# A change to a kernel

A Trainium2 kernel in raw Bass. Each change is traced through the code before it is run; then its result is given, and at the end why.

## The inputs

From the reference program:

~~~python
kernel_name = 'mk_prb_d1_jaxref_r8_0dc7c0'
_drawn_inputs = setup_inputs
def setup_inputs(seed: int=0):
    np.random.seed(seed)
    _w = jnp.asarray
    def _L0_attn_setup():
        import jax, jax.numpy as jnp
        import numpy as np
        HEADS = 16
        DIM_HEAD = 64
        RMS_EPS = 1e-12
        key = jax.random.key(seed)
        k1, k2, k3 = jax.random.split(key, 3)
        b, n, dim = (2, 256, 128)
        dim_inner = HEADS * DIM_HEAD
        x = jax.random.normal(k1, (b, n, dim), dtype=jnp.float32)
        gamma = jnp.ones((dim,), dtype=jnp.float32)
        w_qkv = jax.random.normal(k2, (dim, 3 * dim_inner), dtype=jnp.float32) * dim ** (-0.5)
        w_out = jax.random.normal(k3, (dim_inner, dim), dtype=jnp.float32) * dim_inner ** (-0.5)
        return {'x': x, 'gamma': gamma, 'w_qkv': w_qkv, 'w_out': w_out}
    _L0_attn_in = _L0_attn_setup()
    def _L0_ffn_setup():
        import jax, jax.numpy as jnp
        import numpy as np
        B, S, D, F, E = (2, 256, 128, 512, 8)
        LN_EPS = 1e-05
        def _layer_norm(x, gamma, beta):
            mu = jnp.mean(x, axis=-1, keepdims=True)
            var = jnp.mean(jnp.square(x - mu), axis=-1, keepdims=True)
            return (x - mu) * jax.lax.rsqrt(var + LN_EPS) * gamma + beta
        key = jax.random.key(seed)
        ks = jax.random.split(key, 8)
        def xavier(k, shape):
            fan_in, fan_out = (shape[-1], shape[-2])
            a = jnp.sqrt(6.0 / (fan_in + fan_out))
            return jax.random.uniform(k, shape, jnp.float32, -a, a)
        return {'tgt': jax.random.normal(ks[0], (B, S, D), jnp.float32), 'Wr': xavier(ks[1], (E, D)), 'br': jnp.zeros((E,), jnp.float32), 'W1': xavier(ks[2], (E, F, D)), 'b1': jnp.zeros((E, F), jnp.float32), 'W2': xavier(ks[3], (E, D, F)), 'b2': jnp.zeros((E, D), jnp.float32), 'gamma': jnp.ones((D,), jnp.float32), 'beta': jnp.zeros((D,), jnp.float32)}
    _L0_ffn_in = _L0_ffn_setup()
    _d = {'L0_attn_x': _L0_attn_in['x'], 'L0_attn_gamma': _L0_attn_in['gamma'], 'L0_attn_w_qkv': _L0_attn_in['w_qkv'], 'L0_attn_w_out': _L0_attn_in['w_out'], 'L0_ffn_Wr': _L0_ffn_in['Wr'], 'L0_ffn_br': _L0_ffn_in['br'], 'L0_ffn_W1': _L0_ffn_in['W1'], 'L0_ffn_b1': _L0_ffn_in['b1'], 'L0_ffn_W2': _L0_ffn_in['W2'], 'L0_ffn_b2': _L0_ffn_in['b2'], 'L0_ffn_gamma': _L0_ffn_in['gamma'], 'L0_ffn_beta': _L0_ffn_in['beta']}
    _x0 = _d['L0_attn_x']
    _d['L0_attn_x'] = jax.random.normal(jax.random.fold_in(jax.random.key(seed), 1), (4, 1024, 128), dtype=_x0.dtype)
    del _x0
    return _d
def setup_inputs(seed=0):
    import zlib
    import numpy as np
    out = dict(_drawn_inputs(seed))
    spreads = {'L0_attn_gamma': (1.0, 0.2),
     'L0_ffn_br': (0.0, 0.1),
     'L0_ffn_b1': (0.0, 0.1),
     'L0_ffn_b2': (0.0, 0.1),
     'L0_ffn_gamma': (1.0, 0.2),
     'L0_ffn_beta': (0.0, 0.1)}
    factors = {}
    for name, (base, spread) in spreads.items():
        noise = np.random.default_rng([zlib.crc32(name.encode()), seed]).standard_normal(out[name].shape)
        drawn = base * np.exp(spread * noise) if base else spread * noise
        out[name] = jnp.asarray(drawn.astype(out[name].dtype))
    for name, factor in factors.items():
        out[name] = (out[name] * factor).astype(out[name].dtype)
    return out
~~~

## The kernel

This version passes the check below. Parts that the changes do not touch are left out, as marked.

~~~python
from contextlib import ExitStack
import concourse.bass as bass
from concourse import mybir
ALU = mybir.AluOpType
ACT = mybir.ActivationFunctionType
AX_X = mybir.AxisListType.X
AX_XY = mybir.AxisListType.XY
F32 = mybir.dt.float32
F32R = mybir.dt.float32r
BF16 = mybir.dt.bfloat16
I32 = mybir.dt.int32
U32 = mybir.dt.uint32
P = 128
BANK = 512
LN_EPS = 1e-5
RMS_EPS = 1e-12
TINY = 1e-30
MASKED = -1e30
def attention_and_experts(nc, x, attn_gamma, w_qkv, w_out, w_router, b_router,
                          w1, b1, w2, b2, ffn_gamma, ffn_beta, out):
    BATCH, SEQ, D = x.shape
    EXPERTS, FF, _ = w1.shape
    HEAD = 64
    HEADS = w_out.shape[0] // HEAD
    PAIRS = HEADS // 2
    TILES = SEQ // P
    ALL_TILES = BATCH * TILES
    GROUP = BANK // P
    FT = FF // P
    SCALE = float(HEAD) ** -0.5
# ... lines 31 to 33 left out
    with ExitStack() as whole:
        def sb(ctx, name, shape, dt=F32):
            return ctx.enter_context(nc.sbuf_tensor(name, shape, dt))
        def ps(ctx, name, shape, dt=F32):
            return ctx.enter_context(nc.psum_tensor(name, shape, dt))
        def sem(name):
            return whole.enter_context(nc.semaphore(name))
        acc = sb(whole, "acc", [P, ALL_TILES, D])
# ... lines 42 to 51 left out
        REGIONS = 2
        RT = ALL_TILES // REGIONS
        REGION = 2 * RT + EXPERTS - 1
        SORTED = REGIONS * REGION
        sorted_x = nc.dram_tensor("sorted_x", [SORTED * P, D], F32).ap()
        sorted_y = nc.dram_tensor("sorted_y", [SORTED * P, D], F32).ap()
# ... lines 58 to 89 left out
        RSQRT_STEPS = 11
# ... lines 91 to 104 left out
        with ExitStack() as ph1:
            LOAD = 3
            RESULTS = 3
# ... lines 108 to 125 left out
            before = sb(ph1, "before", [P, EXPERTS, EXPERTS])
# ... lines 127 to 153 left out
            slot = sb(ph1, "slot", [P, RT, EXPERTS])
# ... lines 155 to 193 left out
            def freed(u):
                return u // 4 + 1
            UNROLL = 2 * LOAD
            FIRST = 3
            LOOPS = (SORTED - FIRST - 1) // UNROLL
# ... lines 199 to 620 left out
        wout_loaded = sem("wout_loaded")
        wqk_hi_done = sem("wqk_hi_done")
        wqk_split = sem("wqk_split")
        mask_zeroed = sem("mask_zeroed")
        attn_consts = sem("attn_consts")
# ... lines 626 to 632 left out
        p_split = sem("p_split")
# ... lines 634 to 636 left out
        scores_ready = sem("scores_ready")
        probs_ready = sem("probs_ready")
        pv_done = sem("pv_done")
        heads_out = [sem(f"heads_out{i}") for i in range(2)]
        recip_done = sem("recip_done")
        y_added = sem("y_added")
        stored = sem("stored")
        small2_loaded = sem("small2_loaded")
# ... lines 645 to 648 left out
        with ExitStack() as ph2:
# ... lines 650 to 653 left out
            v_hi = [sb(ph2, f"v_hi{i}", [P, TILES, 2, HEAD + 1], F32R) for i in range(2)]
            v_lo = [sb(ph2, f"v_lo{i}", [P, TILES, 2, HEAD], F32R) for i in range(2)]
            RING = 6
            probs = sb(ph2, "probs", [P, RING, BANK])
            p_hi = sb(ph2, "p_hi", [P, RING, BANK], F32R)
            p_lo = sb(ph2, "p_lo", [P, RING, BANK], F32R)
            heads = sb(ph2, "heads", [HEAD + 1, 2, SEQ])
            wqk_hi = sb(ph2, "wqk_hi", [P, 2, P], F32R)
            wqk_lo = sb(ph2, "wqk_lo", [P, 2, P], F32R)
            wo = sb(ph2, "wo", [HEAD + 1, 2, D + 1])
            ident16 = sb(ph2, "ident16", [P, P], BF16)
            later = sb(ph2, "later", [P, P], BF16)
            row_max = sb(ph2, "row_max", [P, 2, TILES])
            shift = sb(ph2, "shift", [GROUP, 2, P], F32R)
            rden = sb(ph2, "rden", [P, 2, 4])
            fgamma = sb(ph2, "fgamma", [P, D])
            fbeta = sb(ph2, "fbeta", [P, D])
            places = sb(ph2, "places", [P, 2 * GROUP], U32)
# ... lines 672 to 679 left out
            head_ps = ps(ph2, "head_ps", [P, SEQ])
# ... lines 681 to 683 left out
            LAST = [3, 11]
            CH = len(chunks)
            DIAG = [q0 == j * P for _, j, q0 in chunks]
            WIDTH = [(half + 1) * BANK - q0 for half, _, q0 in chunks]
            LAG = 4
            CONSTS = 7
            G = BATCH * 2
            max_parts = [(0, 0), (1, 1), (2, 0), (3, 1), (7, None), (6, None), (5, None), (4, None)]
            MAX_AT = [0, 1, 2, 3, 4, 6, 8, 10]
            PARTS = len(max_parts)
            BEFORE = [-1, -1, 0, 1, 3, 4, 5, 6]
            HALF_MAX = [3, PARTS - 1]
            assert CH % 2 == 0
            PROJECT_AT = [{0: 0, 1: 1, 3: 2, 5: 3}, {1: 4, 5: 5}]
            GATHER_AT = [(1, c) for c in (6, 7, 8, 9, 10, 11)] + [(2, c) for c in (1, 3, 5)]
            COMBINE_AT = [(g, c) for g in (3, 4, 5) for c in (0, 2, 3, 6, 7, 10, 11)][:10 + RSQRT_STEPS]
            COMBINE_STEPS = 11 + RSQRT_STEPS
            Y_AT = [6, 9, 10]
            y_units = [(0, 3), (3, 3), (6, 2)]
            CUT = 11
            MISC_KINDS = ("project", "shift", "y")
            TAKEN_LATER = {"project_lo": "project", "add": "y"}
            def beside(g, c, last):
                order, at = [], g * CH + c
                final = G if last else 2 * G
                if g < final:
                    order.append(("score", g, c))
                if g + 1 < final and c in MAX_AT:
                    order.append(("max", g + 1, MAX_AT.index(c)))
                if c in PROJECT_AT[g % 2] and (g // 2 + 1) * 2 < final:
                    order.append(("project", g // 2 + 1, PROJECT_AT[g % 2][c]))
                    order.append(("project_lo", *order[-1][1:]))
                if g and g < final and c in Y_AT:
                    order.append(("y", g - 1, Y_AT.index(c)))
                    order.append(("add", g - 1, Y_AT.index(c)))
                if g + 1 < final and c == 7:
                    order.append(("shift", g + 1, 0))
                if g < final and c == 1:
                    order.append(("shift", g, 1))
                if (g, c) in GATHER_AT:
                    order.append(("gather", GATHER_AT.index((g, c)), 0))
                if (g, c) in COMBINE_AT:
                    order.append(("combine", COMBINE_AT.index((g, c)), 0))
                if g == G - 3 and c == 10 and not last:
                    order.append(("weights", 0, 0))
                if at >= LAG:
                    order.append(("pv", (at - LAG) // CH, (at - LAG) % CH))
                return order
            def numbered(order, n):
                out_, place = [], {}
                for o in order:
                    if o[0] in MISC_KINDS:
                        place[o] = n
                        out_.append((*o, n))
                        n += 1
                    elif o[0] in TAKEN_LATER:
                        out_.append((*o, place[(TAKEN_LATER[o[0]], *o[1:])]))
                    else:
                        out_.append((*o, None))
                return out_
            def misc_units(order):
                return [o[:3] for o in order if o[0] in MISC_KINDS]
            before_loop = ([(kind, 0, n) for n in range(6) for kind in ("project", "project_lo")]
                           + [("max", 0, m) for m in range(PARTS)]
                           + [("shift", 0, 0)])
            for c in range(CUT):
                before_loop += beside(0, c, False)
            before_loop = numbered(before_loop, 0)
            first_units = misc_units(before_loop)
            MISC0 = len(first_units)
            def plan(last):
                order = []
                for at in range(CUT, G * CH + (LAG if last else CUT)):
                    order += beside(at // CH, at % CH, last)
                if last:
                    order += [(kind, G - 1, n) for n in range(len(y_units)) for kind in ("y", "add")]
                return numbered(order, MISC0)
            MISC = len(misc_units(plan(False)))
            assert MISC % 2 == 0
            def n_max(hp, g, m):
                return hp * (G * PARTS) + (g * PARTS + m)
            def n_chunk(hp, g, c):
                return hp * (G * CH) + (g * CH + c)
            def n_misc(hp, u):
                return hp * MISC + u
            def n_half(hp, g, half):
                return hp * (G * 2) + (g * 2 + half)
            def n_y(hp, g, n):
                return hp * (G * len(y_units)) + (g * len(y_units) + n)
            def n_batch(hp, p):
                return hp * BATCH + p
            def run(walk, eng):
                walk(0, before_loop, False)
                with eng.Fori(0, PAIRS - 1) as hp:
                    walk(hp, plan(False), False)
                walk(PAIRS - 1, plan(True), True)
            with nc.Block() as block:
                @block.sync
                def _(sp):
                    def out_weights(hp):
                        src = w_out.rearrange("(h s c) d -> c h s d", s=2, c=HEAD)
                        sp.dma_start(wo[0:HEAD, :, 0:D], src[:, bass.ds(hp, 1)].rearrange("c h s d -> c (h s) d")
                                     ).then_inc(wout_loaded, 16)
                    def copies(hp, p):
                        i = p % 2
                        sp.wait_ge(hi_done, n_batch(hp, p) * 8 + 8)
                        for s in range(2):
                            k_hi, q_hi = k_a[i][s][0:HEAD, :].bitcast(F32), q_a[i][s][0:HEAD, :].bitcast(F32)
                            sp.dma_start(k_a[i][s][HEAD:P, :].bitcast(F32), k_hi).then_inc(copies_done, 16)
                            sp.dma_start(q_b[i][s][0:HEAD, :].bitcast(F32), q_hi).then_inc(copies_done, 16)
                    sp.dma_start(fgamma[:], ffn_gamma.partition_broadcast(P)).then_inc(small2_loaded, 16)
                    sp.dma_start(fbeta[:], ffn_beta.partition_broadcast(P)).then_inc(small2_loaded, 16)
                    sp.wait_ge(attn_consts, 1)
                    out_weights(0)
                    def lay_shift(hp, g, half):
                        sp.wait_ge(shift_turned, n_half(hp, g, half) + 1)
                        row = q_b[g // 2 % 2][g % 2][HEAD:HEAD + 1, half * BANK:(half + 1) * BANK]
                        sp.dma_start(row.bitcast(F32).rearrange("o (t p) -> o t p", p=P),
                                     shift[:, half].bitcast(F32)).then_inc(shift_done[half], 16)
                    def walk(hp, order, last):
                        for o in order:
                            if o[0] == "shift":
                                lay_shift(hp, o[1], o[2])
                            if o[0] == "project" and o[2] == 3:
                                copies(hp, o[1])
                            if o[0] == "gather" and o[1] == 0:
                                sp.wait_ge(group_taken, hp + 1)
                                sp.dma_start(x_row[:], x_tiles[:, bass.ds(hp * GROUP, GROUP)]).then_inc(x_again, 16)
                            if o[0] == "project" and o[1] == BATCH - 1 and o[2] == 5 and not last:
                                sp.wait_ge(misc_ready, n_misc(hp, o[3]) + 1)
                                qkv_weights(sp, hp + 1)
                            if o[0] == "y" and o[1:3] == (G - 1, len(y_units) - 1) and not last:
                                sp.wait_ge(misc_ready, n_misc(hp, o[3]) + 1)
                                out_weights(hp + 1)
                        if last:
                            sp.wait_ge(comb_step, PAIRS * COMBINE_STEPS)
                            for p in range(BATCH):
                                sp.wait_ge(y_added, n_y(hp, 2 * p + 1, len(y_units) - 1) + 3)
                                sp.dma_start(out_tiles[:, p * TILES:(p + 1) * TILES],
                                             acc[:, p * TILES:(p + 1) * TILES]).then_inc(stored, 16)
                            sp.wait_ge(stored, 16 * BATCH)
                    run(walk, sp)
                @block.gpsimd
                def _(pool):
                    pool.memset(wo[:], 0.0).then_inc(mask_zeroed, 1)
                    for i in range(2):
                        pool.memset(v_hi[i][:, :, :, HEAD:HEAD + 1].bitcast(F32), 1.0).then_inc(mask_zeroed, 1)
                    pool.memset(later[:], 0.0).then_inc(mask_zeroed, 1)
                    pool.wait_ge(mask_zeroed, 4)
                    pool.memset(wo[HEAD:HEAD + 1, :, D:D + 1], 1.0).then_inc(attn_consts, 1)
                    n = 1
                    for i in range(2):
                        for s in range(2):
                            pool.wait_ge(attn_consts, n)
                            pool.memset(k_b[i][s][HEAD:HEAD + 1, :].bitcast(F32), 1.0).then_inc(attn_consts, 1)
                            n += 1
                    pool.wait_ge(attn_consts, n)
                    pool.tensor_copy(ident16[:], ident[:]).then_inc(attn_consts, 1)
                    pool.affine_select(out=later[:], in_=later[:], pattern=[[1, P]], compare_op=ALU.is_ge,
                                       fill=MASKED, base=0, channel_multiplier=-1).then_inc(attn_consts, 1)
                    pool.wait_ge(attn_consts, CONSTS)
                    def walk(hp, order, last):
                        for o in order:
                            if o[0] == "gather" and o[1]:
                                n = o[1] - 1
                                pool.wait_ge(group_taken, hp + 1)
                                pool.sem_inc(waited, 1)
                                pool.indirect_dma_start(
                                    two_y[:, n], None, sorted_y,
                                    bass.IndirectOffsetOnAxis(ap=places[:, n:n + 1], axis=0)).then_inc(gathered, 16)
                            if o[0] != "score":
                                continue
                            _, g, c, _ = o
                            slot = (g * CH + c) % RING
                            pool.wait_ge(probs_ready, n_chunk(hp, g, c) + 1 + 2)
                            w = WIDTH[c]
                            pool.tensor_tensor(p_lo[:, slot, 0:w], probs[:, slot, 0:w],
                                               p_hi[:, slot, 0:w].bitcast(F32),
                                               ALU.subtract).then_inc(p_split, 1)
                    run(walk, pool)
                @block.scalar
                def _(act):
                    act.sem_inc(probs_ready, 2)
                    act.sem_inc(heads_out[0], 1)
                    act.sem_inc(heads_out[1], 1)
                    def w_hi(hp):
                        act.wait_ge(qkv_loaded, hp * 16 + 16)
                        act.activation(wqk_hi[:], w_raw[:, 0:2], ACT.Copy).then_inc(wqk_hi_done, 1)
                    def project(hp, p, n, u):
                        i = p % 2
                        act.wait_ge(misc_ready, n_misc(hp, u) + 1)
                        src = misc_ps[u % 2]
                        if n < 4:
                            dst, cols = (q_a, k_a)[n // 2][i], slice(n % 2 * BANK, (n % 2 + 1) * BANK)
                            for s in range(2):
                                act.activation(dst[s][0:HEAD, cols], src[s * HEAD:(s + 1) * HEAD, :],
                                               ACT.Copy).then_inc(hi_done, 1)
                        else:
                            t = (n - 4) * GROUP
                            act.activation(v_hi[i][:, t:t + GROUP, :, 0:HEAD],
                                           src[:].rearrange("p (t s c) -> p t s c", s=2, c=HEAD),
                                           ACT.Copy).then_inc(v_hi_done, 1)
# ... lines 886 to 890 left out
                    def walk(hp, order, last):
                        for o in order:
                            kind, g, c, u = o
                            if kind == "score":
                                half, j, q0 = chunks[c]
                                width = (half + 1) * BANK - q0
                                act.wait_ge(scores_ready, n_chunk(hp, g, c) + 1)
                                act.wait_ge(pv_done, n_chunk(hp, g, c) + 1)
                                for p in (probs, p_hi):
                                    ins = act.activation(p[:, (g * CH + c) % RING, 0:width],
                                                         score_ps[(g * CH + c) % 2][:, 0:width], ACT.Exp,
                                                         scale=SCALE)
                                ins.then_inc(probs_ready, 1)
                            elif kind == "project":
                                project(hp, g, c, u)
                            elif kind == "weights":
                                w_hi(hp + 1)
                            elif kind == "shift":
                                shifts(hp, g, c, u)
                            elif kind == "pv" and c in LAST:
                                half = LAST.index(c)
                                cols = slice(half * BANK, (half + 1) * BANK)
                                act.wait_ge(pv_done, n_chunk(hp, g, c) + 1 + RING)
                                act.activation(heads[:, g % 2, cols], head_ps[0:HEAD + 1, cols],
                                               ACT.Copy).then_inc(heads_out[half], 1)
                    run(walk, act)
                @block.vector
                def _(dve):
                    def w_lo(hp):
                        dve.wait_ge(wqk_hi_done, hp + 1)
                        dve.tensor_tensor(wqk_lo[:], w_raw[:, 0:2], wqk_hi[:].bitcast(F32),
                                          ALU.subtract).then_inc(wqk_split, 1)
                    def project(hp, p, n, u):
                        i = p % 2
                        if n >= 4:
                            t = (n - 4) * GROUP
                            dve.wait_ge(v_hi_done, n_batch(hp, p) * 2 + (n - 3))
                            dve.tensor_tensor(v_lo[i][:, t:t + GROUP],
                                              misc_ps[u % 2][:].rearrange("p (t s c) -> p t s c", s=2, c=HEAD),
                                              v_hi[i][:, t:t + GROUP, :, 0:HEAD].bitcast(F32),
                                              ALU.subtract).then_inc(v_done, 1)
                            return
                        cols = slice(n % 2 * BANK, (n % 2 + 1) * BANK)
                        src = misc_ps[u % 2]
                        for s in range(2):
                            dve.wait_ge(hi_done, n_batch(hp, p) * 8 + (n * 2 + s + 1))
                            hi = (q_a, k_a)[n // 2][i][s][0:HEAD, cols].bitcast(F32)
                            lo = q_a[i][s][HEAD:P, cols] if n < 2 else k_b[i][s][0:HEAD, cols]
                            ins = dve.tensor_tensor(lo, src[s * HEAD:(s + 1) * HEAD, :], hi, ALU.subtract)
                        ins.then_inc(lo_done, 1)
# ... lines 941 to 948 left out
                    def combine(hp, part):
# ... lines 950 to 987 left out
                        else:
                            dve.tensor_tensor(x_row[:], x_row[:], fbeta[:].unsqueeze(1).broadcast_to(over),
                                              ALU.add).then_inc(comb_step, 1)
                            dve.wait_ge(comb_step, hp * COMBINE_STEPS + (part + 1))
                            ins = dve.tensor_tensor(acc[:, toks], acc[:, toks], x_row[:], ALU.add)
                        ins.then_inc(comb_step, 1)
                    def denominators(hp, g, n, u):
                        t0, tiles = y_units[n]
                        src = misc_ps[u % 2][:, 0:tiles * (D + 1)].rearrange("p (t d) -> p t d", t=tiles)
                        dve.wait_ge(misc_ready, n_misc(hp, u) + 1)
                        dve.reciprocal(rden[:, u % 2, 0:tiles], src[:, :, D]).then_inc(recip_done, 1)
                    def add_y(hp, g, n, u):
                        t0, tiles = y_units[n]
                        src = misc_ps[u % 2][:, 0:tiles * (D + 1)].rearrange("p (t d) -> p t d", t=tiles)
                        dve.wait_ge(recip_done, n_y(hp, g, n) + 1)
                        for t in range(tiles):
                            row = acc[:, g // 2 * TILES + t0 + t]
                            ins = dve.scalar_tensor_tensor(out=row, in0=src[:, t, 0:D], scalar=rden[:, u % 2, t:t + 1],
                                                           in1=row, op0=ALU.mult, op1=ALU.add)
                        ins.then_inc(y_added, 1)
                    dve.sem_inc(pv_done, RING)
                    dve.sem_inc(y_added, 2)
                    w_lo(0)
                    def walk(hp, order, last):
                        for o in order:
                            kind, g, c, u = o
                            if kind == "max":
                                maximum(hp, g, c)
                            elif kind == "project_lo":
                                project(hp, g, c, u)
                            elif kind == "weights":
                                w_lo(hp + 1)
                            elif kind == "y":
                                denominators(hp, g, c, u)
                            elif kind == "add":
                                add_y(hp, g, c, u)
                            elif kind == "gather" and g == 0:
                                dve.tensor_copy(places[:].rearrange("p (n q) -> p n q", n=2),
                                                slots[:, :, bass.ds(hp * GROUP, GROUP)]).then_inc(group_taken, 1)
                            elif kind == "combine":
                                combine(hp, g)
                    run(walk, dve)
                @block.tensor
                def _(pe):
                    def misc_read(hp, kind, g, n):
                        if kind == "project" and n < 4:
                            pe.wait_ge(lo_done, n_batch(hp, g) * 4 + (n + 1))
                        elif kind == "project":
                            pe.wait_ge(v_done, n_batch(hp, g) * 2 + (n - 3))
                        elif kind == "shift":
                            pe.wait_ge(shift_turned, n_half(hp, g, n) + 1)
                        else:
                            pe.wait_ge(y_added, n_y(hp, g, n) + 3)
                    def misc_bank(hp, u):
                        if u >= 2:
                            misc_read(hp, *units[u - 2])
                        if 0 <= u - MISC0 < 2:
                            kind, g, n = misc_units(plan(False))[u - MISC0 - 2]
                            misc_read(hp, kind, g - (BATCH if kind == "project" else G), n)
                        return misc_ps[u % 2]
                    def project(hp, p, n, u):
                        toks = (p % BATCH) * SEQ
                        dst = misc_bank(hp, u)
                        if n < 4:
                            w = n // 2
                            cols = slice(toks + n % 2 * BANK, toks + (n % 2 + 1) * BANK)
                            if n == 0:
                                pe.wait_ge(wqk_split, hp + (p // BATCH + 1))
                            pe.matmul(dst[:], wqk_hi[:, w], nT_hi[:, cols], start=True, stop=False)
                            pe.matmul(dst[:], wqk_hi[:, w], nT_lo[:, cols], start=False, stop=False)
                            ins = pe.matmul(dst[:], wqk_lo[:, w], nT_hi[:, cols], start=False, stop=True)
                        else:
                            for q in range(GROUP):
                                t0 = toks + ((n - 4) * GROUP + q) * P
                                ins = pe.matmul(dst[:, q * P:(q + 1) * P], nT[:, t0:t0 + P], w_raw[:, 2],
                                                start=True, stop=True)
                        ins.then_inc(misc_ready, 1)
# ... lines 1065 to 1091 left out
                    def score(hp, g, c):
# ... lines 1093 to 1097 left out
                        if g == 0 and c == 0:
                            pe.wait_ge(attn_consts, CONSTS)
                        if j == 0:
                            pe.wait_ge(shift_done[half], hp * (16 * G) + (16 * g + 16))
                        pe.matmul(dst, k_a[i][s][:, keys], q_a[i][s][:, qs], start=True, stop=False)
                        ins = pe.matmul(dst, k_b[i][s][:, keys], q_b[i][s][:, qs], start=False, stop=not DIAG[c])
                        if DIAG[c]:
                            ins = pe.matmul(dst[:, 0:P], ident16[:], later[:], start=False, stop=True)
                        ins.then_inc(scores_ready, 1)
                    def values(hp, g, c):
                        half, j, q0 = chunks[c]
                        i, s = g // 2 % 2, g % 2
                        width = (half + 1) * BANK - q0
                        pe.wait_ge(p_split, n_chunk(hp, g, c) + 1)
                        if j == 0:
                            pe.wait_ge(heads_out[half], hp * G + (g + 1))
                        if c == 0:
                            pe.wait_ge(v_done, n_batch(hp, g // 2) * 2 + 2)
                        slot, cols = (g * CH + c) % RING, slice(q0, (half + 1) * BANK)
                        pe.matmul(head_ps[0:HEAD + 1, cols], v_hi[i][:, j, s], p_hi[:, slot, 0:width],
                                  start=(j == 0), stop=False)
                        pe.matmul(head_ps[0:HEAD, cols], v_lo[i][:, j, s], p_hi[:, slot, 0:width],
                                  start=False, stop=False)
                        pe.matmul(head_ps[0:HEAD + 1, cols], v_hi[i][:, j, s], p_lo[:, slot, 0:width],
                                  start=False, stop=c in LAST).then_inc(pv_done, 1)
                    def project_out(hp, g, n, u):
                        t0, tiles = y_units[n]
                        dst = misc_bank(hp, u)
                        if n == 0:
                            pe.wait_ge(heads_out[0], hp * G + (g + 2))
                            pe.wait_ge(heads_out[1], hp * G + (g + 2))
                            if g == 0:
                                pe.wait_ge(wout_loaded, hp * 16 + 16)
                        for t in range(tiles):
                            q0 = (t0 + t) * P
                            ins = pe.matmul(dst[:, t * (D + 1):(t + 1) * (D + 1)], heads[:, g % 2, q0:q0 + P],
                                            wo[:, g % 2], start=True, stop=True)
                        ins.then_inc(misc_ready, 1)
                    units = []
                    def walk(hp, order, last):
                        units[:] = first_units + ([] if order is before_loop else misc_units(order))
                        for kind, g, c, u in order:
                            if kind == "score":
                                score(hp, g, c)
                            elif kind == "max":
                                max_scores_of(hp, g, c)
                            elif kind == "project":
                                project(hp, g, c, u)
                            elif kind == "shift":
                                shifts(hp, g, c, u)
                            elif kind == "pv":
                                values(hp, g, c)
                            elif kind == "y":
                                project_out(hp, g, c, u)
                    run(walk, pe)
_INS = ['L0_attn_x', 'L0_attn_gamma', 'L0_attn_w_qkv', 'L0_attn_w_out', 'L0_ffn_Wr', 'L0_ffn_br', 'L0_ffn_W1',
        'L0_ffn_b1', 'L0_ffn_W2', 'L0_ffn_b2', 'L0_ffn_gamma', 'L0_ffn_beta']
_OUTS = [((4, 1024, 128), 'float32')]
def kernel(**inputs):
# ... lines 1157 to 1162 left out
    for name in _INS:
        a = _np.ascontiguousarray(inputs[name])
        arrays[f"in_{name}_dram"] = a
        args.append(nc.dram_tensor(f"in_{name}_dram", a.shape, _mybir.dt.from_np(a.dtype), kind="ExternalInput").ap())
    for i, (shape, dtype) in enumerate(_OUTS):
        dt = _mybir.dt.from_np(_np.dtype(dtype))
        args.append(nc.dram_tensor(f"out_{i}_dram", shape, dt, kind="ExternalOutput").ap())
# ... lines 1170 to 1174 left out
~~~

## The check

Each version is built for the chip and then run in the instruction-level simulator with its race detector on. The run must end, and the outputs must be finite and agree with the reference within bounds. A version can fail by a data race, a semaphore race, a deadlock, NaN or inf, wrong values, a read of memory that it has not written, or a refusal by the build. The simulator fills memory that was never written with NaN and refuses most reads of bytes that still belong to an earlier tile.

## Change 1, to the kernel above

~~~diff
--- before.py
+++ after.py
@@ -637,8 +637,12 @@
         scores_ready = sem("scores_ready")
         probs_ready = sem("probs_ready")
         pv_done = sem("pv_done")
-        heads_out = [sem(f"heads_out{i}") for i in range(2)]
-        recip_done = sem("recip_done")
+        raw_out = sem("raw_out")
+        den_folded = [sem(f"den_folded{i}") for i in range(2)]
+        inverted = sem("inverted")
+        inv_stored = [sem(f"inv_stored{i}") for i in range(2)]
+        scale_spread = [sem(f"scale_spread{i}") for i in range(2)]
+        normalised = sem("normalised")
         y_added = sem("y_added")
         stored = sem("stored")
         small2_loaded = sem("small2_loaded")
@@ -654,18 +658,24 @@
             v_hi = [sb(ph2, f"v_hi{i}", [P, TILES, 2, HEAD + 1], F32R) for i in range(2)]
             v_lo = [sb(ph2, f"v_lo{i}", [P, TILES, 2, HEAD], F32R) for i in range(2)]
             RING = 6
-            probs = sb(ph2, "probs", [P, RING, BANK])
+            PROBS = 4
+            probs = sb(ph2, "probs", [P, PROBS, BANK])
             p_hi = sb(ph2, "p_hi", [P, RING, BANK], F32R)
             p_lo = sb(ph2, "p_lo", [P, RING, BANK], F32R)
-            heads = sb(ph2, "heads", [HEAD + 1, 2, SEQ])
+            raw = sb(ph2, "raw", [HEAD + 1, 2, BANK])
+            heads = sb(ph2, "heads", [P, 2, SEQ])
+            FOLD = 16
+            den = sb(ph2, "den", [FOLD, 2, BANK // FOLD])
+            inv = sb(ph2, "inv", [FOLD, 2, BANK // FOLD])
+            scale = sb(ph2, "scale", [HEAD, 2, BANK])
+            inv_rows = nc.dram_tensor("inv_rows", [2, BANK], F32).ap()
             wqk_hi = sb(ph2, "wqk_hi", [P, 2, P], F32R)
             wqk_lo = sb(ph2, "wqk_lo", [P, 2, P], F32R)
-            wo = sb(ph2, "wo", [HEAD + 1, 2, D + 1])
+            wo = sb(ph2, "wo", [P, D])
             ident16 = sb(ph2, "ident16", [P, P], BF16)
             later = sb(ph2, "later", [P, P], BF16)
             row_max = sb(ph2, "row_max", [P, 2, TILES])
             shift = sb(ph2, "shift", [GROUP, 2, P], F32R)
-            rden = sb(ph2, "rden", [P, 2, 4])
             fgamma = sb(ph2, "fgamma", [P, D])
             fbeta = sb(ph2, "fbeta", [P, D])
             places = sb(ph2, "places", [P, 2 * GROUP], U32)
@@ -686,7 +696,7 @@
             DIAG = [q0 == j * P for _, j, q0 in chunks]
             WIDTH = [(half + 1) * BANK - q0 for half, _, q0 in chunks]
             LAG = 4
-            CONSTS = 7
+            CONSTS = 6
             G = BATCH * 2
             max_parts = [(0, 0), (1, 1), (2, 0), (3, 1), (7, None), (6, None), (5, None), (4, None)]
             MAX_AT = [0, 1, 2, 3, 4, 6, 8, 10]
@@ -698,9 +708,8 @@
             GATHER_AT = [(1, c) for c in (6, 7, 8, 9, 10, 11)] + [(2, c) for c in (1, 3, 5)]
             COMBINE_AT = [(g, c) for g in (3, 4, 5) for c in (0, 2, 3, 6, 7, 10, 11)][:10 + RSQRT_STEPS]
             COMBINE_STEPS = 11 + RSQRT_STEPS
-            Y_AT = [6, 9, 10]
-            y_units = [(0, 3), (3, 3), (6, 2)]
-            CUT = 11
+            Y_AT = {(0, 6): 0, (1, 1): 1}
+            CUT = 14
             MISC_KINDS = ("project", "shift", "y")
             TAKEN_LATER = {"project_lo": "project", "add": "y"}
             def beside(g, c, last):
@@ -713,9 +722,13 @@
                 if c in PROJECT_AT[g % 2] and (g // 2 + 1) * 2 < final:
                     order.append(("project", g // 2 + 1, PROJECT_AT[g % 2][c]))
                     order.append(("project_lo", *order[-1][1:]))
-                if g and g < final and c in Y_AT:
-                    order.append(("y", g - 1, Y_AT.index(c)))
-                    order.append(("add", g - 1, Y_AT.index(c)))
+                if g >= 2 and g < final and (g % 2, c) in Y_AT:
+                    order.append(("y", g // 2 - 1, Y_AT[g % 2, c]))
+                    order.append(("add", g // 2 - 1, Y_AT[g % 2, c]))
+                if (at - 6) >= 0 and (at - 6) // CH < final and (at - 6) % CH in LAST:
+                    order.append(("invert", (at - 6) // CH, LAST.index((at - 6) % CH)))
+                if (at - 10) >= 0 and (at - 10) // CH < final and (at - 10) % CH in LAST:
+                    order.append(("normalise", (at - 10) // CH, LAST.index((at - 10) % CH)))
                 if g + 1 < final and c == 7:
                     order.append(("shift", g + 1, 0))
                 if g < final and c == 1:
@@ -747,16 +760,16 @@
                            + [("max", 0, m) for m in range(PARTS)]
                            + [("shift", 0, 0)])
             for c in range(CUT):
-                before_loop += beside(0, c, False)
+                before_loop += beside(c // CH, c % CH, False)
             before_loop = numbered(before_loop, 0)
             first_units = misc_units(before_loop)
             MISC0 = len(first_units)
             def plan(last):
                 order = []
-                for at in range(CUT, G * CH + (LAG if last else CUT)):
+                for at in range(CUT, G * CH + CUT):
                     order += beside(at // CH, at % CH, last)
                 if last:
-                    order += [(kind, G - 1, n) for n in range(len(y_units)) for kind in ("y", "add")]
+                    order += [(kind, BATCH - 1, n) for n in range(2) for kind in ("y", "add")]
                 return numbered(order, MISC0)
             MISC = len(misc_units(plan(False)))
             assert MISC % 2 == 0
@@ -768,8 +781,8 @@
                 return hp * MISC + u
             def n_half(hp, g, half):
                 return hp * (G * 2) + (g * 2 + half)
-            def n_y(hp, g, n):
-                return hp * (G * len(y_units)) + (g * len(y_units) + n)
+            def n_y(hp, p, n):
+                return hp * (BATCH * 2) + (p * 2 + n)
             def n_batch(hp, p):
                 return hp * BATCH + p
             def run(walk, eng):
@@ -781,9 +794,18 @@
                 @block.sync
                 def _(sp):
                     def out_weights(hp):
-                        src = w_out.rearrange("(h s c) d -> c h s d", s=2, c=HEAD)
-                        sp.dma_start(wo[0:HEAD, :, 0:D], src[:, bass.ds(hp, 1)].rearrange("c h s d -> c (h s) d")
-                                     ).then_inc(wout_loaded, 16)
+                        sp.dma_start(wo[:], w_out[bass.ds(hp * P, P), :]).then_inc(wout_loaded, 16)
+                    def fold_denominator(hp, g, half):
+                        sp.wait_ge(raw_out, n_half(hp, g, half) + 1)
+                        sp.dma_start(den[:, half], raw[HEAD:HEAD + 1, half].rearrange("o (f n) -> o f n", f=FOLD)
+                                     ).then_inc(den_folded[half], 16)
+                    def spread_inverse(hp, g, half):
+                        sp.wait_ge(inverted, n_half(hp, g, half) + 1)
+                        sp.dma_start(inv_rows[half].rearrange("(f n) -> f n", f=FOLD), inv[:, half]
+                                     ).then_inc(inv_stored[half], 16)
+                        sp.wait_ge(inv_stored[half], hp * (16 * G) + (16 * g + 16))
+                        sp.dma_start(scale[:, half], inv_rows[half].partition_broadcast(HEAD)
+                                     ).then_inc(scale_spread[half], 16)
                     def copies(hp, p):
                         i = p % 2
                         sp.wait_ge(hi_done, n_batch(hp, p) * 8 + 8)
@@ -793,7 +815,6 @@
                             sp.dma_start(q_b[i][s][0:HEAD, :].bitcast(F32), q_hi).then_inc(copies_done, 16)
                     sp.dma_start(fgamma[:], ffn_gamma.partition_broadcast(P)).then_inc(small2_loaded, 16)
                     sp.dma_start(fbeta[:], ffn_beta.partition_broadcast(P)).then_inc(small2_loaded, 16)
-                    sp.wait_ge(attn_consts, 1)
                     out_weights(0)
                     def lay_shift(hp, g, half):
                         sp.wait_ge(shift_turned, n_half(hp, g, half) + 1)
@@ -812,29 +833,30 @@
                             if o[0] == "project" and o[1] == BATCH - 1 and o[2] == 5 and not last:
                                 sp.wait_ge(misc_ready, n_misc(hp, o[3]) + 1)
                                 qkv_weights(sp, hp + 1)
-                            if o[0] == "y" and o[1:3] == (G - 1, len(y_units) - 1) and not last:
+                            if o[0] == "pv" and o[2] in LAST:
+                                fold_denominator(hp, o[1], LAST.index(o[2]))
+                            if o[0] == "invert":
+                                spread_inverse(hp, o[1], o[2])
+                            if o[0] == "y" and o[1:3] == (BATCH - 1, 1) and not last:
                                 sp.wait_ge(misc_ready, n_misc(hp, o[3]) + 1)
                                 out_weights(hp + 1)
                         if last:
                             sp.wait_ge(comb_step, PAIRS * COMBINE_STEPS)
                             for p in range(BATCH):
-                                sp.wait_ge(y_added, n_y(hp, 2 * p + 1, len(y_units) - 1) + 3)
+                                sp.wait_ge(y_added, n_y(hp, p, 1) + 3)
                                 sp.dma_start(out_tiles[:, p * TILES:(p + 1) * TILES],
                                              acc[:, p * TILES:(p + 1) * TILES]).then_inc(stored, 16)
                             sp.wait_ge(stored, 16 * BATCH)
                     run(walk, sp)
                 @block.gpsimd
                 def _(pool):
-                    pool.memset(wo[:], 0.0).then_inc(mask_zeroed, 1)
                     for i in range(2):
                         pool.memset(v_hi[i][:, :, :, HEAD:HEAD + 1].bitcast(F32), 1.0).then_inc(mask_zeroed, 1)
                     pool.memset(later[:], 0.0).then_inc(mask_zeroed, 1)
-                    pool.wait_ge(mask_zeroed, 4)
-                    pool.memset(wo[HEAD:HEAD + 1, :, D:D + 1], 1.0).then_inc(attn_consts, 1)
-                    n = 1
+                    pool.wait_ge(mask_zeroed, 3)
+                    n = 0
                     for i in range(2):
                         for s in range(2):
-                            pool.wait_ge(attn_consts, n)
                             pool.memset(k_b[i][s][HEAD:HEAD + 1, :].bitcast(F32), 1.0).then_inc(attn_consts, 1)
                             n += 1
                     pool.wait_ge(attn_consts, n)
@@ -857,15 +879,13 @@
                             slot = (g * CH + c) % RING
                             pool.wait_ge(probs_ready, n_chunk(hp, g, c) + 1 + 2)
                             w = WIDTH[c]
-                            pool.tensor_tensor(p_lo[:, slot, 0:w], probs[:, slot, 0:w],
+                            pool.tensor_tensor(p_lo[:, slot, 0:w], probs[:, (g * CH + c) % PROBS, 0:w],
                                                p_hi[:, slot, 0:w].bitcast(F32),
                                                ALU.subtract).then_inc(p_split, 1)
                     run(walk, pool)
                 @block.scalar
                 def _(act):
                     act.sem_inc(probs_ready, 2)
-                    act.sem_inc(heads_out[0], 1)
-                    act.sem_inc(heads_out[1], 1)
                     def w_hi(hp):
                         act.wait_ge(qkv_loaded, hp * 16 + 16)
                         act.activation(wqk_hi[:], w_raw[:, 0:2], ACT.Copy).then_inc(wqk_hi_done, 1)
@@ -896,8 +916,10 @@
                                 width = (half + 1) * BANK - q0
                                 act.wait_ge(scores_ready, n_chunk(hp, g, c) + 1)
                                 act.wait_ge(pv_done, n_chunk(hp, g, c) + 1)
-                                for p in (probs, p_hi):
-                                    ins = act.activation(p[:, (g * CH + c) % RING, 0:width],
+                                if order is not before_loop or g * CH + c >= PROBS:
+                                    act.wait_ge(p_split, n_chunk(hp, g, c) - PROBS + 1)
+                                for p, ring in ((probs, PROBS), (p_hi, RING)):
+                                    ins = act.activation(p[:, (g * CH + c) % ring, 0:width],
                                                          score_ps[(g * CH + c) % 2][:, 0:width], ACT.Exp,
                                                          scale=SCALE)
                                 ins.then_inc(probs_ready, 1)
@@ -911,8 +933,9 @@
                                 half = LAST.index(c)
                                 cols = slice(half * BANK, (half + 1) * BANK)
                                 act.wait_ge(pv_done, n_chunk(hp, g, c) + 1 + RING)
-                                act.activation(heads[:, g % 2, cols], head_ps[0:HEAD + 1, cols],
-                                               ACT.Copy).then_inc(heads_out[half], 1)
+                                act.wait_ge(normalised, n_half(hp, g, half) + 1)
+                                act.activation(raw[:, half], head_ps[0:HEAD + 1, cols],
+                                               ACT.Copy).then_inc(raw_out, 1)
                     run(walk, act)
                 @block.vector
                 def _(dve):
@@ -991,22 +1014,23 @@
                             dve.wait_ge(comb_step, hp * COMBINE_STEPS + (part + 1))
                             ins = dve.tensor_tensor(acc[:, toks], acc[:, toks], x_row[:], ALU.add)
                         ins.then_inc(comb_step, 1)
-                    def denominators(hp, g, n, u):
-                        t0, tiles = y_units[n]
-                        src = misc_ps[u % 2][:, 0:tiles * (D + 1)].rearrange("p (t d) -> p t d", t=tiles)
+                    def invert(hp, g, half):
+                        dve.wait_ge(den_folded[half], hp * (16 * G) + (16 * g + 16))
+                        dve.reciprocal(inv[:, half], den[:, half]).then_inc(inverted, 1)
+                    def normalise(hp, g, half):
+                        cols = slice(half * BANK, (half + 1) * BANK)
+                        i, s = g // 2 % 2, g % 2
+                        dve.wait_ge(scale_spread[half], hp * (16 * G) + (16 * g + 16))
+                        dve.tensor_tensor(heads[s * HEAD:(s + 1) * HEAD, i, cols], raw[0:HEAD, half], scale[:, half],
+                                          ALU.mult).then_inc(normalised, 1)
+                    def add_y(hp, p, n, u):
+                        toks = slice(p * TILES + n * GROUP, p * TILES + (n + 1) * GROUP)
                         dve.wait_ge(misc_ready, n_misc(hp, u) + 1)
-                        dve.reciprocal(rden[:, u % 2, 0:tiles], src[:, :, D]).then_inc(recip_done, 1)
-                    def add_y(hp, g, n, u):
-                        t0, tiles = y_units[n]
-                        src = misc_ps[u % 2][:, 0:tiles * (D + 1)].rearrange("p (t d) -> p t d", t=tiles)
-                        dve.wait_ge(recip_done, n_y(hp, g, n) + 1)
-                        for t in range(tiles):
-                            row = acc[:, g // 2 * TILES + t0 + t]
-                            ins = dve.scalar_tensor_tensor(out=row, in0=src[:, t, 0:D], scalar=rden[:, u % 2, t:t + 1],
-                                                           in1=row, op0=ALU.mult, op1=ALU.add)
-                        ins.then_inc(y_added, 1)
+                        dve.tensor_tensor(acc[:, toks], misc_ps[u % 2][:].rearrange("p (t d) -> p t d", t=GROUP),
+                                          acc[:, toks], ALU.add).then_inc(y_added, 1)
                     dve.sem_inc(pv_done, RING)
                     dve.sem_inc(y_added, 2)
+                    dve.sem_inc(normalised, 2)
                     w_lo(0)
                     def walk(hp, order, last):
                         for o in order:
@@ -1017,8 +1041,10 @@
                                 project(hp, g, c, u)
                             elif kind == "weights":
                                 w_lo(hp + 1)
-                            elif kind == "y":
-                                denominators(hp, g, c, u)
+                            elif kind == "invert":
+                                invert(hp, g, c)
+                            elif kind == "normalise":
+                                normalise(hp, g, c)
                             elif kind == "add":
                                 add_y(hp, g, c, u)
                             elif kind == "gather" and g == 0:
@@ -1043,7 +1069,7 @@
                             misc_read(hp, *units[u - 2])
                         if 0 <= u - MISC0 < 2:
                             kind, g, n = misc_units(plan(False))[u - MISC0 - 2]
-                            misc_read(hp, kind, g - (BATCH if kind == "project" else G), n)
+                            misc_read(hp, kind, g - (G if kind == "shift" else BATCH), n)
                         return misc_ps[u % 2]
                     def project(hp, p, n, u):
                         toks = (p % BATCH) * SEQ
@@ -1104,13 +1130,13 @@
                         if DIAG[c]:
                             ins = pe.matmul(dst[:, 0:P], ident16[:], later[:], start=False, stop=True)
                         ins.then_inc(scores_ready, 1)
-                    def values(hp, g, c):
+                    def values(hp, g, c, started):
                         half, j, q0 = chunks[c]
                         i, s = g // 2 % 2, g % 2
                         width = (half + 1) * BANK - q0
                         pe.wait_ge(p_split, n_chunk(hp, g, c) + 1)
-                        if j == 0:
-                            pe.wait_ge(heads_out[half], hp * G + (g + 1))
+                        if j == 0 and (started or g):
+                            pe.wait_ge(raw_out, n_half(hp, g, half) - 1)
                         if c == 0:
                             pe.wait_ge(v_done, n_batch(hp, g // 2) * 2 + 2)
                         slot, cols = (g * CH + c) % RING, slice(q0, (half + 1) * BANK)
@@ -1120,18 +1146,15 @@
                                   start=False, stop=False)
                         pe.matmul(head_ps[0:HEAD + 1, cols], v_hi[i][:, j, s], p_lo[:, slot, 0:width],
                                   start=False, stop=c in LAST).then_inc(pv_done, 1)
-                    def project_out(hp, g, n, u):
-                        t0, tiles = y_units[n]
+                    def project_out(hp, p, n, u):
                         dst = misc_bank(hp, u)
-                        if n == 0:
-                            pe.wait_ge(heads_out[0], hp * G + (g + 2))
-                            pe.wait_ge(heads_out[1], hp * G + (g + 2))
-                            if g == 0:
-                                pe.wait_ge(wout_loaded, hp * 16 + 16)
-                        for t in range(tiles):
-                            q0 = (t0 + t) * P
-                            ins = pe.matmul(dst[:, t * (D + 1):(t + 1) * (D + 1)], heads[:, g % 2, q0:q0 + P],
-                                            wo[:, g % 2], start=True, stop=True)
+                        pe.wait_ge(normalised, n_half(hp, 2 * p + 1, n) + 3)
+                        if p == 0 and n == 0:
+                            pe.wait_ge(wout_loaded, hp * 16 + 16)
+                        for t in range(GROUP):
+                            q0 = (n * GROUP + t) * P
+                            ins = pe.matmul(dst[:, t * D:(t + 1) * D], heads[:, p % 2, q0:q0 + P], wo[:],
+                                            start=True, stop=True)
                         ins.then_inc(misc_ready, 1)
                     units = []
                     def walk(hp, order, last):
@@ -1146,7 +1169,7 @@
                             elif kind == "shift":
                                 shifts(hp, g, c, u)
                             elif kind == "pv":
-                                values(hp, g, c)
+                                values(hp, g, c, order is not before_loop)
                             elif kind == "y":
                                 project_out(hp, g, c, u)
                     run(walk, pe)
~~~

### Trace

1. The hunks in order.
 - Semaphores: `heads_out` and `recip_done` go. `raw_out`, `den_folded[2]`, `inverted`, `inv_stored[2]`, `scale_spread[2]` and `normalised` come.
 - Buffers: `probs` has 4 slots. `raw`, `den`, `inv`, `scale` and DRAM `inv_rows` are new; `heads` is [128,2,1024] and `wo` is [128,128]; `rden` goes.
 - `CONSTS` is 6, `Y_AT` is a dict, `CUT` is 14.
 - `beside` gains `invert` and `normalise`; y is per batch.
 - `before_loop` uses `c // CH, c % CH`. `plan` ends at `G * CH + CUT` for both values of `last`; the tail has two y units of batch 3.
 - `n_y` is per batch.
 - SP gets `fold_denominator` and `spread_inverse`; the Pool setup shrinks and its split reads `% PROBS`.
 - ScalarE gets a `p_split` wait and copies into `raw`; VectorE gets `invert`, `normalise` and a plain add.
 - TensorE gets new waits in `values` and `project_out`, and a new `misc_read` offset.

2. Numbers: SEQ 1024, BATCH 4, TILES 8, G 8, PAIRS 8. `LAST = [3, 11]` with half 0 over j 0..3 and half 1 over j 0..7 gives CH 12. One pair has 96 chunks.

3. Space: `probs` drops 4096 bytes per partition, `raw` adds 4096, `scale` 4096, `den` and `inv` 128 x 2 = 256 each. `wo` goes from 1032 to 512, `rden` drops 32. `heads` stays 8192. Net growth is about 4 KiB; the total cannot be formed, since other allocations are left out.

4. Constants: four `k_b` memsets, `ident16` and `later` make 6 = `CONSTS`. `mask_zeroed` has two `v_hi` and one `later`, so 3. The old ones column in `wo` is gone with its reader, and `out_weights(0)` fills all 128 partitions, so dropping `sp.wait_ge(attn_consts, 1)` leaves no writer unordered with it.

5. Does a slot of `probs` get overwritten early? Chunk 4 reuses slot 0, and ScalarE waits `p_split` >= 4 - 4 + 1 = 1, the split of chunk 0. Chunk 6 also waits `pv_done` >= 7, which with the 6 seeded means pv 0 is done, so `p_hi` slot 0 is free. In the loop the wait continues at n - 3. Both rings are covered.

6. The raw chain for (g, half). ScalarE waits `normalised` >= n_half + 1. With 2 seeded, that is n_half - 1 real increments, the last being (g-1, half). That normalise waited for `scale_spread`, which follows the inverse store, the invert and the den fold. So `raw`, `den`, `inv`, `scale` and `inv_rows` of the previous use are all finished. The DMA semaphores are one per half, with 16g + 16 per pair of 128, and only one DMA of a half is in flight. The Trainium skill's DMA page warns about two DMAs in flight on one semaphore; the chain rules that out here.

7. `head_ps`: `values` with j == 0 waits `raw_out` >= n_half(g, half) - 1, so (g-1, half) has been copied. For g = 0 in `before_loop` there is nothing earlier. The copy order (0,0), (0,1), (1,0) matches n_half.

8. `heads`: normalise (g, half) writes index g//2%2. Its earlier reader is `project_out` of batch p-2, whose `misc_ready` VectorE already waited on in `add_y`. Batch p's second y is at trip 24p + 37, and normalise of 2p+4 begins at 24p + 61. `project_out` asks for n_half(2p+1, n) + 3, which is seed 2 plus the wanted one. Normalise (2p+1,0) sits at 24p + 25 and y(p,0) at 24p + 30; normalise (2p+1,1) at 24p + 33 and y(p,1) at 24p + 37. Neither y waits on a later entry in program order.

9. Operands: `raw[0:HEAD]` and `scale` both start at partition 0, so the quadrant warning on the VectorE page does not apply; the output at partition 64 for s = 1 is a legal start. In `add_y` only one input is PSUM. Each y matmul writes 128 columns, four filling one bank, each with `start=True` and no accumulation, so clearing bits harms nothing.

10. Loop trips of `plan(False)`: at runs 14..109. pv entries are chunks 10..105, 96 of them, after `before_loop` gave 0..9 (at 4..13). Normalise (0,0) is at 13, inside `before_loop`, and (8,0) at 109, inside the loop, standing for the next pair. y(3,0) is at g = 8, c = 6 and y(3,1) at (9, 1) = 109. MISC = 24 projects + 16 shifts + 8 y = 48, even. The steady trip is consistent.

11. The last trip: `plan(True)` previously ended at `G * CH + LAG` = 100, so pv reached at - 4 = 95, the last chunk. It now ends at 110. Which entries does `beside` guard? `score`, `max`, `project`, `shift` and `y` test `final` = 8. `invert` tests `(at - 6) // CH < final`, and `normalise` likewise. The pv line is `if at >= LAG: order.append(("pv", (at - LAG) // CH, (at - LAG) % CH))`, with no upper test, and no hunk touches it: between the hunks at 713/722 and 747/760 the offset grows only by the four lines shown as added.

12. Followed: at = 100..109 in `plan(True)` yields pv (8,0)..(8,9). TensorE calls `values(7, 8, 0)`, which waits `p_split` >= n_chunk(7,8,0) + 1 = 672 + 96 + 1 = 769. `p_split` is raised once per `score` entry by Pool: 14 chunks in `before_loop`, 7 x 96 = 672 in the loop, and 14..95 = 82 in the last walk, together 768. Nothing else raises it. TensorE stops for ever.

13. The other engines follow. At (8,3), ScalarE waits `pv_done` >= 768 + 3 + 1 + 6 = 778, while at most 768 + 6 = 774 arrive. SP's `fold_denominator(7, 8, 0)` waits on `raw_out`, which never comes. The appended y units of batch 3 lie behind the stuck TensorE entry, so `add_y` waits on `misc_ready`, and the output store never starts.

14. Inverts and normalises for group 7 sit at up to 95 + 10 = 105; those of half 1 need pv 95, issued at trip 99, before the stop. They do not help TensorE past 769.

15. Weighing: the hang is certain on every schedule, from printed lines only. The buffer chains of steps 5 to 8 show no unordered access that would be met earlier. The 4 KiB space growth is the only other uncertainty. The forecast is a deadlock in the last pair's walk.

Verdict before the run: it deadlocks (chance of passing: 3 in 100).

### Result

The version deadlocked.

~~~text
DeadlockException: Deadlock detected!
simulate(): machine quiescent with 7 timeline(s) still parked — deadlock:
  The program has branches, so an instruction said to be still to come may never run.
  Core 0: PE is stuck at I-9538 (EventSemaphore, just before kernel.py:1143): p_split (Sem156) is 768 and must be >= 769. Everything found on this core that adds to it has run; PL I-3956 (TensorTensor, kernel.py:882) is the last in program order.
  Core 0: PL is stuck at I-9605 (EventSemaphore, just after kernel.py:882): barrier_Pool_Activation_PE_DVE_SP_gather (Sem96) is 0 and must be >= 4. ACT I-9596 (Drain, just after kernel.py:937) would add 1, but comes 3 instructions after I-5540, where ACT is stuck; 3 more instructions would add to it.
  Core 0: ACT is stuck at I-5540 (EventSemaphore, just before kernel.py:937): pv_done (Sem163) is 774 and must be >= 778. PE I-9541 (Matmult, kernel.py:1147) would add 1, but comes 3 instructions after I-9538, where PE is stuck; 9 more instructions would add to it.
  Core 0: SP is stuck at I-3263 (DMACopy, kernel.py:800): raw_out (Sem164) is 128 and must be >= 129. ACT I-5541 (Activation, kernel.py:937) would add 1, but comes 1 instruction after I-5540, where ACT is stuck.
  Core 0: DVE is stuck at I-6611 (TensorTensor, kernel.py:1029): misc_ready (Sem151) is 382 and must be >= 383. PE I-9584 (Matmult, kernel.py:1156) would add 1, but comes 36 instructions after I-9538, where PE is stuck; 1 more instruction would add to it.
~~~

## Trying a fix

Steps 11 and 12 found it: PE's `p_split` at 768, needing 769, is `values(7, 8, 0)`. ACT's `pv_done` 774 against 778 is the consequence in step 13. The pv line needs the `final` bound its neighbours have; shortening `plan(True)` would drop the last normalises.

~~~diff
--- before.py
+++ after.py
@@ -740,5 +740,5 @@
                 if g == G - 3 and c == 10 and not last:
                     order.append(("weights", 0, 0))
-                if at >= LAG:
+                if at >= LAG and (at - LAG) // CH < final:
                     order.append(("pv", (at - LAG) // CH, (at - LAG) % CH))
                 return order
~~~

The last walk then ends its pv entries at (7,11), while invert and normalise (7,1) stay at 101 and 105, before the two appended y units. Earlier walks keep their entries, since their `final` is 16. DVE's wait for `misc_ready` 383 of 384 shows that its last normalises already ran. The final y units and stores, and the output values, are what remains untested; the `y_added` target, 66, equals 64 plus 2 seeded. Chance of passing: 91 in 100.

The patched version passed the check.

The run confirms that the guard is enough: the last walk ends and the tail y units, stores and values agree with the reference. The patched version was not run on a chip. The patch cures the fault, since the ten pv entries without a score are gone. It adds no wait and gives up no overlap and no part of the change. Filtering those entries in `plan(True)`, with its range kept, would be another place to mend. The remark that a shorter `plan(True)` would drop the last normalises needs narrowing: ending it at `G * CH + LAG` again would drop invert and normalise (7,1), at 101 and 105, while normalise (7,0), at 97, would stay.

## Why change 1 failed

The deciding rule is that a wait for a value above all the increments never ends, and it comes from the code's own counts. The hang-debugging page of the Trainium skill lists unsatisfiable semaphore waits as a hang cause, so a chip would hang too (not run). Before the change the same unbounded pv line was safe, because the range `LAG` gave the last walk ended at that walk's last chunk.

The trace in hindsight. The verdict before the run was right, and steps 11 and 12 decided it; the message also bears out the waits of step 13. Step 2 took the 12 chunks from `LAST` with `chunks` left out, and the printed 768 = 8 x 96 bears it out. The patched version differs from the failing one only by the guard, so the space doubt of step 3 is settled for the build, and the buffer chains of steps 5 to 8 are settled for the simulator.

To carry over. When the range of a software-pipelined schedule is lengthened for a new late stage, check every delayed entry in it for an upper bound, and compare the last wait value with the total of increments.
